# A change to a kernel

A Trainium2 kernel in raw Bass. Each change is traced through the code before it is run; then its result is given, and at the end why.

## The inputs

The reference program's inputs, by name, type and shape:

~~~text
L0_attn_x: float32 [2, 2048, 256]
L0_attn_Wq: float32 [2, 128, 256]
L0_attn_Wk: float32 [128, 256]
L0_attn_Wv: float32 [128, 256]
L0_attn_Wo: float32 [256, 256]
L0_ffn_Wg: float32 [256, 8]
L0_ffn_bg: float32 [8]
L0_ffn_Wt: float32 [256, 1]
L0_ffn_bt: float32 [1]
L0_ffn_W1: float32 [8, 256, 1024]
L0_ffn_b1: float32 [8, 1024]
L0_ffn_W2: float32 [8, 1024, 256]
L0_ffn_b2: float32 [8, 256]
L0_c: float32 [2, 256]
L0_wmod: float32 [256, 1536]
~~~

## The kernel

This version passes the check below. Parts that the changes do not touch are left out, as marked.

~~~python
from contextlib import ExitStack
import concourse.bass as bass
from concourse import mybir
F32 = mybir.dt.float32
F32R = mybir.dt.float32r
ALU = mybir.AluOpType
ACT = mybir.ActivationFunctionType
AX_X = mybir.AxisListType.X
P = 128
B, T, D = 2, 2048, 256
HS, NH = 128, 2
E, FF = 8, 1024
KD = D // P
NT = T // P
TILES = B * NT
FT = FF // P
UNIT = 4
UTOK = UNIT * P
UNITS = TILES // UNIT
QKV = (NH + 2) * HS
ROT = (NH + 1) * HS
SCALE = float(HS) ** -0.5
EPS = 1e-5
XS = 6
PT_SLOTS = 3
NG = E + 1
MAX_THRESHOLD = 0.125
GT = NT // 2
WO_STEPS = 7
G1_STEPS, G2_STEPS = 2, 12
PAIRS = 2
FS = FT // 2
GROUPS = B * E * PAIRS * FS
SLOTS = 4
SPLIT_STEPS = 12
def ok(t):
    return 0 <= t < NT
def groups_of(t):
    return (t + 2) // 2
def blocks_of(t, g):
    return range(2 * g, min(2 * g + 2, t + 1))
def chunks_of(t):
    return t // 4 + 1
def stages_by_kind():
    kinds = {k: [(k, t, 0) for t in range(NT)] for k in ("hT", "qkv", "rope", "rotT", "O", "Y", "gate")}
    kinds.update({k: [(k, s, 0) for s in range(-3, NT + 2)] for k in ("norm", "rstd", "xn")})
    kinds["wo"] = [("wo", 0, 0)]
    kinds.update({k: [(k, half, 0) for half in range(NT // GT)] for k in ("G1", "G2")})
    kinds["normT"] = [("normT", s, 0) for s in range(-2, NT + 3)]
    for k in ("S", "M", "E"):
        kinds[k] = [(k, t, 4 * h + c) for t in range(NT) for h in range(NH) for c in range(chunks_of(t))]
    kinds["N"] = [("N", t, h) for t in range(NT) for h in range(NH)]
    for k in ("T", "PV"):
        kinds[k] = [(k, t, g) for t in range(NT) for g in range(groups_of(t))]
    return kinds
STAGES = stages_by_kind()
AT = {stage: n + 1 for stages in STAGES.values() for n, stage in enumerate(stages)}
TOTAL = {kind: len(stages) for kind, stages in STAGES.items()}
# ... lines 59 to 64 left out
        after = [("rotT", t, 0, "DVE")]
# ... lines 66 to 121 left out
        before = [("hT", t + 1, 0, "POOL")]
# ... lines 123 to 126 left out
PATIENCE = {
# ... lines 128 to 134 left out
PASS_ON = 220
def order_stages(patience):
    queues, ends, free, orders = {}, {}, {}, {}
    for stages in STAGES.values():
        for stage in stages:
# ... lines 140 to 147 left out
    while heads:
        best = None
        for (engine, kind), i in heads.items():
# ... lines 151 to 159 left out
            if kind == "T" and engine in ("PE", "ACT") and i >= PT_SLOTS:
                after = after + [(*STAGES["PV"][i - PT_SLOTS], "PE")]
            if any(x not in ends for x in after):
                continue
            start = max([free[engine]] + [ends[x] + (PASS_ON if x[3] != engine else 60) for x in after
                                          if not (engine == "PE" and kind == "T" and x[0] == "PV")])
            rank = (start + patience[engine].get(kind, 0), start)
            if best is None or rank < best[0]:
                best = (rank, engine, kind, stage, start, length, bank)
        _, engine, kind, stage, start, length, bank = best
        ends[(*stage, engine)] = free[engine] = start + length
        orders[engine].append(stage)
        if bank:
# ... lines 173 to 178 left out
ORDER, _ = order_stages(PATIENCE)
def turns(kinds, banks):
    bank, before, last = {}, {}, [None] * banks
    for n, stage in enumerate(stage for stage in ORDER["PE"] if stage[0] in kinds):
        bank[stage], before[stage] = n % banks, last[n % banks]
        last[n % banks] = stage
    return bank, before
T_BANK, T_BEFORE = turns(("T", "normT"), 2)
_, M_BEFORE = turns(("qkv", "Y", "rotT"), 1)
def adaln_block(nc, x, wqkvT, woT, wgt, bgt, w1, b1, w2, b2, c, wmod, cos, sin, ident, mask, out):
    xf = x.rearrange("b (t p) d -> p (b t) d", p=P)
    of = out.rearrange("b (t p) d -> p (b t) d", p=P)
    x1_dram = nc.dram_tensor("x1_scratch", [P, TILES, D], F32).ap()
    gT_dram = nc.dram_tensor("gates_scratch", [B, E, T], F32).ap()
    outer = ExitStack()
    with outer:
        def sem(name):
            return outer.enter_context(nc.semaphore(name))
        def psum(name, shape):
            return outer.enter_context(nc.psum_tensor(name, shape, F32))
        def keep(name, shape, dt=F32):
            return outer.enter_context(nc.sbuf_tensor(name, shape, dt))
# ... lines 201 to 257 left out
        def load_weights(eng, q):
            e, f = q // FS % E, q % FS
            eng.dma_start(w1_raw[:, q % 2, :, :], w1[e].rearrange("(k p) n -> p k n", p=P)[
                :, :, f * 2 * P:(f + 1) * 2 * P]).then_inc(l_raw[q % 2], 16)
            eng.dma_start(w2_raw[:, q % 2, :, :], w2[e, f * 2 * P:(f + 1) * 2 * P, :].rearrange(
                "(i p) n -> p i n", p=P)).then_inc(l_raw[q % 2], 16)
# ... lines 264 to 292 left out
        def wait_alone(eng, *waits):
            waits = [(w, v if isinstance(v, int) else eng.to_reg(v)) for w, v in waits]
            eng.wait_ge(l_ident, 16)
            for w in waits:
                eng.wait_ge(*w)
        attention = ExitStack()
        with attention:
            def sb(name, shape, dt=F32):
                return attention.enter_context(nc.sbuf_tensor(name, shape, dt))
# ... lines 302 to 325 left out
            def h2_cols(b, t):
                return h2f[:, b, t // 8, :, t % 8 * P:(t % 8 + 1) * P]
# ... lines 328 to 337 left out
            def done(sem_, b, kind, t, g=0, times=1, minus=0):
                return (sem_, b * (TOTAL[kind] * times) + AT[kind, t, g] * times - minus)
            def batch_end(eng, b):
                wait_alone(eng, (act_hf, (b + 1) * TOTAL["normT"]),
                           (dve_G2, b * (NT // GT * G2_STEPS) + NT // GT * G2_STEPS),
                           (dve_x1, b * NT + NT))
            attention_block = ExitStack()
            block = attention_block.enter_context(nc.Block())
            def free_after(n):
                return max(t for t in range(NT) if t % XS == n % XS)
# ... lines 348 to 389 left out
            def x_loaded(b, t):
                per = len(range(t % XS, NT, XS))
                return s_x[t % XS], b * (per * 16) + (t // XS + 1) * 16
# ... lines 393 to 412 left out
                def m_bank_free(b, stage):
                    was = M_BEFORE[stage]
                    if was:
                        reader = {"qkv": act_V, "Y": dve_x1, "rotT": dve_rot}[was[0]]
                        pe.wait_ge(*done(reader, b, *was))
                def t_bank_free(b, stage):
                    was = T_BEFORE[stage]
                    if was:
                        pe.wait_ge(*done(dve_T if was[0] == "T" else act_hf, b, *was))
# ... lines 422 to 608 left out
                def step(ins):
                    made[0] += 1
                    ins.then_inc(s_pre_d, 1)
                    dve.wait_ge(s_pre_d, made[0])
# ... lines 613 to 674 left out
                            def step(ins, n):
                                ins.then_inc(dve_G2, 1)
                                dve.wait_ge(*done(dve_G2, b, "G2", t, 0, G2_STEPS, G2_STEPS - n))
# ... lines 678 to 745 left out
                            def step(ins, n):
                                ins.then_inc(dve_wo, 1)
                                dve.wait_ge(*done(dve_wo, b, "wo", 0, 0, WO_STEPS, WO_STEPS - n))
# ... lines 749 to 825 left out
        with mixture:
            def mx(name, shape, dt=F32):
                return mixture.enter_context(nc.sbuf_tensor(name, shape, dt))
# ... lines 829 to 848 left out
            def acc_of(b, p, u):
                return h2f[:, b, p, :, u * UTOK:(u + 1) * UTOK]
            def parts(n):
                return n // (E * PAIRS * FS), n // (PAIRS * FS) % E, n // FS % PAIRS, n % FS
            def slice_of(n):
                return n // (PAIRS * FS) * FS + n % FS
            A11, A12, A22, S1, S2, S3, S4 = range(7)
            B11, B21, B22, T1, T2, T3, T4 = range(7)
            MADE = ("c11", "c22", "c21", "c12")
            USED = ("c11", "c21", "c22", "c12")
            WHERE = {"c11": (0, 0), "c12": (0, 1), "c21": (1, 0), "c22": (1, 1)}
            def made(n, block):
                return n * 4 + MADE.index(block)
            def used(n, block):
                return n * 4 + USED.index(block)
            def adds_before(r):
                return r - PAIRS * (1 + r // (E * PAIRS))
            LAST = B * E * PAIRS - 1
            TURNS = ([(0, p, i) for p in range(PAIRS) for i in range(FS)]
                     + [(1, p, i) for p in (1, 0) for i in range(FS)])
            TURN_AT = {}
            for k in range(16):
                TURN_AT[GROUPS - 15 + k if k >= 8 else (E + 1) * PAIRS * FS + k] = k
            def turn_source(k):
                b, p, i = TURNS[k]
                r = LAST - PAIRS if (b, p) == (1, 1) else (b * E + E - 1) * PAIRS + p
                return b, p, i // 2, i % 2, r
            def slab_of(k):
                b, p, i = TURNS[k]
                v = (b * PAIRS + p) * 2 + i // 2
                return v, slabs[v % 4].rearrange("p t d -> p (t d)")[:, i % 2 * 2 * D:(i % 2 + 1) * 2 * D]
            with nc.Block() as block:
# ... lines 881 to 883 left out
                    def load_gates(r):
                        b, e, p = parts(r * FS)[0:3]
                        if e == 0 and p == 0:
                            sp.wait_ge(s_gT[b], NT * 16)
                        if r > 0:
                            sp.wait_ge(dve_evict, r * 4)
                        sp.dma_start(g_rows[:], gT_dram[b, e, p * 2 * UTOK:(p + 1) * 2 * UTOK].partition_broadcast(
                            P)).then_inc(l_g, 16)
                    def load_x1(v):
                        sp.dma_start(slabs[v % 4], x1_dram[:, v * UNIT:(v + 1) * UNIT, :]).then_inc(l_x1[v % 4], 16)
                    def store(v):
                        sp.wait_ge(pool_out, 2 * v + 2 if v < 4 else 2 * v + 6)
                        sp.dma_start(of[:, v * UNIT:(v + 1) * UNIT, :], slabs[v % 4]).then_inc(s_out[v % 4], 16)
                    def store_then_load(v):
                        store(v)
                        sp.wait_ge(s_out[v % 4], 16)
                        load_x1(v + 4)
# ... lines 901 to 933 left out
                    def product(n, bank, a, b_, start, stop):
                        p, slot = parts(n)[2], slice_of(n) % SLOTS
                        hi, lo = w1_hi[slot][:, a, :], w1_lo[slot][:, a, :]
                        nc.tensor.matmul(bank, hi, t_hi[p][:, b_, :], start=start, stop=False, skip_group_check=True)
                        nc.tensor.matmul(bank, hi, t_lo[p][:, b_, :], start=False, stop=False, skip_group_check=True)
                        nc.tensor.matmul(bank, lo, t_hi[p][:, b_, :], start=False, stop=stop,
                                         skip_group_check=True).then_inc(pe_prod, 1)
                    def tokens_ready(n, b_):
                        b, e, p, f = parts(n)
                        if e > 0 or f > 0:
                            return
                        if b == 0 and p == 0:
                            if b_ in (B11, B21, B22):
                                pe.wait_ge(t_raw, (B11, B21, B22).index(b_) + 1)
                            else:
                                pe.wait_ge(t_low, (T2, T3, T1, T4).index(b_) + 1)
                        else:
                            pe.wait_ge(pool_tlo, (2 * b + p) * 6)
# ... lines 952 to 971 left out
                    def turned(source, bank, tiles, made_by):
                        for i, t in enumerate(tiles):
                            for k in range(KD):
                                last = nc.tensor.transpose(bank[:, i * D + k * P:i * D + (k + 1) * P],
                                                           source[:, k, t * P:(t + 1) * P], ident_sb[:])
                        last.then_inc(made_by, 1)
                    def turn(n):
                        k = TURN_AT[n]
                        b, p, u, half, r = turn_source(k)
                        pe.wait_ge(dve_u2, min(n + 1, GROUPS))
                        pe.wait_ge(pool_acc if u else dve_acc, adds_before(r) + 1)
                        turned(acc_of(b, p, u), bank_b, (2 * half, 2 * half + 1), pe_turn)
# ... lines 984 to 1011 left out
                        if up:
                            tokens_ready(n, T1)
                            if n > 0:
                                pe.wait_ge(dve_c12, n)
                            product(n, bank_h, S1, T1, True, False)
                            tokens_ready(n, T4)
                            pe.wait_ge(dve_u3, n + 1)
                            product(n, bank_g, A22, T4, False, True)
                        if n in TURN_AT:
                            turn(n)
                        if n > 0:
                            down(n - 1, "c22")
                        if up:
                            tokens_ready(n, B22)
                            pe.wait_ge(dve_c22, n + 1)
                            product(n, bank_h, S4, B22, False, True)
                        else:
                            pe.wait_ge(dve_evict, LAST * 4 + 2)
                            for i, bank in enumerate((bank_a, bank_g)):
                                if i == 0:
                                    pe.wait_ge(act_hi, made(GROUPS - 1, "c11") + 1)
                                else:
                                    pe.wait_ge(dve_c21, GROUPS)
                                turned(y_sb, bank, (2 * i, 2 * i + 1), pe_fin)
                        if n > 0:
                            down(n - 1, "c12")
                    pe.wait_ge(dve_evict, LAST * 4 + 4)
                    pe.wait_ge(dve_c12, GROUPS)
                    turned(c_sb, bank_h, (0, 1), pe_fin)
                    pe.wait_ge(dve_turn, len(TURNS))
                    turned(c_sb, bank_b, (2, 3), pe_fin)
                @block.scalar
                def _(act):
                    h = h2f[:, 0, 0, :, :]
                    nc.scalar.activation(t_hi[0][:, B11, :], h[:, 0, 0:UTOK], ACT.Copy).then_inc(t_cast, 1)
                    nc.scalar.activation(t_hi[0][:, B21:B22 + 1, :], h[:, 1, :].rearrange("p (u n) -> p u n", u=2),
                                         ACT.Copy).then_inc(t_cast, 1)
                    for i, (m, part) in enumerate(((2, T2), (3, T3), (1, T1), (4, T4))):
                        act.wait_ge(t_sum, m)
                        nc.scalar.activation(t_hi[0][:, part, :], t_sums[:, part - T1, :],
                                             ACT.Copy).then_inc(t_cast, 1)
                    def hidden(n, name, source):
                        e, f = parts(n)[1], 2 * parts(n)[3] + WHERE[name][0]
                        m = made(n, name)
                        bias = b1_cols[:, e * FT + f:e * FT + f + 1]
                        if m >= 2:
                            act.wait_ge(dve_lo, m - 1)
                        nc.scalar.activation(g_sb[:, m % 2, :], source, ACT.Gelu_apprx_tanh, bias=bias).then_inc(act_g, 1)
                        if m >= 6:
                            before = m - 6
                            act.wait_ge(pe_down, used(before // 4, MADE[before % 4]) + 1)
                        nc.scalar.activation(h_hi[:, m % 6, :], source, ACT.Gelu_apprx_tanh, bias=bias).then_inc(act_hi, 1)
                    def cast_tokens(n):
                        b, e, p, f = parts(n + FS)
                        if n + FS >= GROUPS or e > 0 or f == FS - 1:
                            return
                        k = 2 * b + p - 1
                        x = h2f[:, b, p, :, :]
                        if f == 0:
                            if b > 0:
                                act.wait_ge(pe_prod, 7 * (n + FS - E * PAIRS * FS + (E - 1) * PAIRS * FS + FS))
                            nc.scalar.activation(t_hi[p][:, B11, :], x[:, 0, 0:UTOK], ACT.Copy).then_inc(act_traw, 1)
                            nc.scalar.activation(t_hi[p][:, B21:B22 + 1, :], x[:, 1, :].rearrange(
                                "p (u n) -> p u n", u=2), ACT.Copy).then_inc(act_traw, 1)
                        else:
                            for i, part in enumerate((T1, T3) if f == 1 else (T2, T4)):
                                act.wait_ge(dve_tsum, k * 4 + 2 * f + i - 1)
                                nc.scalar.activation(t_hi[p][:, part, :], t_sums[:, part - T1, :],
                                                     ACT.Copy).then_inc(act_tsum, 1)
                    for n in range(GROUPS):
                        b, e, p, f = parts(n)
                        act.wait_ge(pe_prod, 7 * n + 1)
                        if n > 0:
                            act.wait_ge(dve_c22, n)
                        nc.scalar.activation(p1_u3[:], bank_a, ACT.Copy).then_inc(act_p1, 1)
                        act.wait_ge(pe_prod, 7 * n + 3)
                        hidden(n, "c11", bank_a)
                        act.wait_ge(dve_c22, n + 1)
                        hidden(n, "c22", c_sb[:, 0, :])
                        act.wait_ge(dve_c21, n + 1)
                        hidden(n, "c21", c_sb[:, 1, :])
                        act.wait_ge(dve_c12, n + 1)
                        hidden(n, "c12", c_sb[:, 0, :])
                        cast_tokens(n)
                @block.vector
                def _(dve):
                    h = h2f[:, 0, 0, :, :]
                    t_f32 = lambda part: t_sums[:, part - T1, :]
                    nc.vector.tensor_tensor(t_f32(T1), h[:, 0, UTOK:2 * UTOK], h[:, 0, 0:UTOK],
                                            ALU.subtract).then_inc(t_sum, 1)
                    dve.wait_ge(t_sum, 1)
                    nc.vector.tensor_tensor(t_f32(T2), h[:, 1, UTOK:2 * UTOK], t_f32(T1),
                                            ALU.subtract).then_inc(t_sum, 1)
                    nc.vector.tensor_tensor(t_f32(T3), h[:, 1, UTOK:2 * UTOK], h[:, 0, UTOK:2 * UTOK],
                                            ALU.subtract).then_inc(t_sum, 1)
                    dve.wait_ge(t_sum, 2)
                    nc.vector.tensor_tensor(t_f32(T4), h[:, 1, 0:UTOK], t_f32(T2),
                                            ALU.subtract).then_inc(t_sum, 1)
                    dve.wait_ge(t_sum, 4)
                    for i, part in enumerate((T2, T3, T1, T4)):
                        dve.wait_ge(t_cast, 3 + i)
                        nc.vector.tensor_tensor(t_lo[0][:, part, :], t_f32(part), t_hi[0][:, part, :].bitcast(F32),
                                                ALU.subtract).then_inc(t_low, 1)
                    def low(n, name):
                        m = made(n, name)
                        dve.wait_ge(act_g, m + 1)
                        dve.wait_ge(act_hi, m + 1)
                        nc.vector.tensor_tensor(h_lo[:, m % 6, :], g_sb[:, m % 2, :], h_hi[:, m % 6, :].bitcast(F32),
                                                ALU.subtract).then_inc(dve_lo, 1)
                    def evict(n, u):
                        b, e, p, f = parts(n)
                        r = n // FS
                        dve.wait_ge(l_g, (r + 1) * 16)
                        if e > 0:
                            dve.wait_ge(pool_acc, adds_before(r))
                            dve.wait_ge(dve_acc, adds_before(r) + (u if r < LAST else 0))
                        elif b + p == 0:
                            dve.wait_ge(t_cast, 2)
                            dve.wait_ge(t_raw, 3)
                        else:
                            dve.wait_ge(pool_tlo, (2 * b + p) * 6)
                            dve.wait_ge(act_traw, (2 * b + p) * 2)
                        to = acc_of(b, p, u) if e == 0 else y_sb
                        if r == LAST and u == 1:
                            dve.wait_ge(act_hi, 4 * GROUPS)
                            to = c_sb
                        for k in range(KD):
                            if k == 0:
                                dve.wait_ge(pe_y, r * 2 + u + 1)
                            else:
                                dve.wait_ge(pe_down, used(n, "c21" if u == 0 else "c12") + 1)
                            nc.vector.scalar_tensor_tensor(to[:, k, :], y_banks[u][k], b2_cols[:, e, k:k + 1],
                                                           g_rows[:, u * UTOK:(u + 1) * UTOK], ALU.add,
                                                           ALU.mult).then_inc(dve_evict, 1)
                        if u == 0 and e > 0 and r < LAST:
                            acc = acc_of(b, p, 0)
                            dve.wait_ge(dve_evict, r * 4 + 2)
                            nc.vector.tensor_tensor(acc, acc, y_sb[:], ALU.add).then_inc(dve_acc, 1)
                    def scaled(to, bank, b, done_):
                        nc.vector.tensor_tensor(to.rearrange("p (t d) -> p t d", d=D),
                                                bank.rearrange("p (t d) -> p t d", d=D),
                                                out_gates[:, b:b + 1, D:2 * D].broadcast_to([P, 2, D]),
                                                ALU.mult).then_inc(done_, 1)
                    def turn(n):
                        k = TURN_AT[n]
                        dve.wait_ge(pe_turn, k + 1)
                        if k > 0:
                            dve.wait_ge(pool_out, k)
                        scaled(o_sb[:], bank_b, TURNS[k][0], dve_turn)
                    def sum_tokens(n):
                        b, e, p, f = parts(n + FS)
                        if n + FS >= GROUPS or e > 0 or f > 1:
                            return
                        k = 2 * b + p - 1
                        x = h2f[:, b, p, :, :]
                        part_of = lambda part: t_sums[:, part - T1, :]
                        if f == 0:
                            if k == 0:
                                dve.wait_ge(t_low, 4)
                            else:
                                dve.wait_ge(pool_tlo, 6 * k)
                            nc.vector.tensor_tensor(part_of(T1), x[:, 0, UTOK:2 * UTOK], x[:, 0, 0:UTOK],
                                                    ALU.subtract).then_inc(dve_tsum, 1)
                            nc.vector.tensor_tensor(part_of(T3), x[:, 1, UTOK:2 * UTOK], x[:, 0, UTOK:2 * UTOK],
                                                    ALU.subtract).then_inc(dve_tsum, 1)
                        else:
                            dve.wait_ge(dve_tsum, k * 4 + 1)
                            nc.vector.tensor_tensor(part_of(T2), x[:, 1, UTOK:2 * UTOK], part_of(T1),
                                                    ALU.subtract).then_inc(dve_tsum, 1)
                            dve.wait_ge(dve_tsum, k * 4 + 3)
                            nc.vector.tensor_tensor(part_of(T4), x[:, 1, 0:UTOK], part_of(T2),
                                                    ALU.subtract).then_inc(dve_tsum, 1)
                    dve.wait_ge(l_b2, 16)
                    for n in range(GROUPS + 1):
                        ups = n < GROUPS
                        ends = n % FS == 0 and n > 0
                        if 0 < n <= GROUPS:
                            low(n - 1, "c12")
                        if ups:
                            dve.wait_ge(act_p1, n + 1)
                            dve.wait_ge(pe_prod, 7 * n + 2)
                            if n > 0:
                                dve.wait_ge(dve_c12, n)
                            nc.vector.tensor_tensor(u2[:], bank_b, p1_u3[:], ALU.add).then_inc(dve_u2, 1)
                        if n > 1 and n % FS == 1:
                            evict(n - 2, 1)
                        if ups:
                            dve.wait_ge(dve_u2, n + 1)
                            dve.wait_ge(pe_prod, 7 * n + 4)
                            nc.vector.tensor_tensor(p1_u3[:], bank_g, u2[:], ALU.add).then_inc(dve_u3, 1)
                            low(n, "c11")
                            dve.wait_ge(dve_u3, n + 1)
                            dve.wait_ge(pe_prod, 7 * n + 5)
                            if n > 0:
                                dve.wait_ge(act_hi, made(n - 1, "c12") + 1)
                            nc.vector.tensor_tensor(c_sb[:, 0, :], bank_h, p1_u3[:], ALU.add).then_inc(dve_c22, 1)
                            dve.wait_ge(pe_prod, 7 * n + 6)
                            if n > 0:
                                dve.wait_ge(act_hi, made(n - 1, "c21") + 1)
                            nc.vector.tensor_tensor(c_sb[:, 1, :], bank_g, u2[:], ALU.add).then_inc(dve_c21, 1)
                        if ends:
                            evict(n - 1, 0)
                        if ups:
                            dve.wait_ge(pe_prod, 7 * n + 7)
                            dve.wait_ge(act_hi, made(n, "c22") + 1)
                            nc.vector.tensor_tensor(c_sb[:, 0, :], bank_h, u2[:], ALU.add).then_inc(dve_c12, 1)
                        if ups:
                            if n in TURN_AT:
                                turn(n)
                            low(n, "c22")
                            low(n, "c21")
                            sum_tokens(n)
                    turn(GROUPS)
                    dve.wait_ge(dve_c22, GROUPS)
                    dve.wait_ge(dve_c12, GROUPS)
                    for i, (to, bank) in enumerate(((p1_u3[:], bank_a), (u2[:], bank_g))):
                        dve.wait_ge(pe_fin, i + 1)
                        scaled(to, bank, B - 1, dve_fin)
                    evict(GROUPS - 1, 1)
                    dve.wait_ge(dve_lo, 4 * GROUPS)
                    for i, (to, bank) in enumerate(((g_sb[:, 0, :], bank_h), (g_sb[:, 1, :], bank_b))):
                        dve.wait_ge(pe_fin, i + 3)
                        scaled(to, bank, B - 1, dve_fin)
                    dve.wait_ge(dve_fin, 4)
                    dve.wait_ge(pool_out, len(TURNS))
                    tile = slabs[3].rearrange("p t d -> p (t d)")[:, 2 * D:4 * D]
                    nc.vector.tensor_tensor(tile, tile, g_sb[:, 1, :], ALU.add).then_inc(dve_out, 1)
                @block.gpsimd
                def _(pool):
                    h = h2f[:, 0, 0, :, :]
                    for i, (part, k, u) in enumerate(((B11, 0, 0), (B21, 1, 0), (B22, 1, 1))):
                        pool.wait_ge(t_cast, 1 if part == B11 else 2)
                        nc.gpsimd.tensor_tensor(t_lo[0][:, part, :], h[:, k, u * UTOK:(u + 1) * UTOK],
                                                t_hi[0][:, part, :].bitcast(F32), ALU.subtract).then_inc(t_raw, 1)
                    def tokens(b, p):
                        x = h2f[:, b, p, :, :]
                        k = 2 * b + p - 1
                        hi, lo = t_hi[p], t_lo[p]
                        pool.wait_ge(act_traw, 2 * k + 2)
                        nc.gpsimd.tensor_tensor(lo[:, B11, :], x[:, 0, 0:UTOK], hi[:, B11, :].bitcast(F32),
                                                ALU.subtract).then_inc(pool_tlo, 1)
                        nc.gpsimd.tensor_tensor(lo[:, B21:B22 + 1, :], x[:, 1, :].rearrange("p (u n) -> p u n", u=2),
                                                hi[:, B21:B22 + 1, :].bitcast(F32), ALU.subtract).then_inc(pool_tlo, 1)
                        for i, part in enumerate((T1, T3, T2, T4)):
                            pool.wait_ge(act_tsum, 4 * k + i + 1)
                            if part != T4:
                                pool.wait_ge(dve_tsum, 4 * k + (4 if part == T2 else 3))
                            nc.gpsimd.tensor_tensor(lo[:, part, :], t_sums[:, part - T1, :],
                                                    hi[:, part, :].bitcast(F32), ALU.subtract).then_inc(pool_tlo, 1)
                    def split(q):
                        if q >= SLOTS:
                            before = q - SLOTS
                            n = before // FS * (PAIRS * FS) + FS + before % FS
                            pool.wait_ge(pe_down, 4 * (n + 1))
                        split_weights(pool, q, w1_hi[q % SLOTS], w1_lo[q % SLOTS], w2_both[q % SLOTS])
                    def add(r):
                        b, e, p = parts(r * FS)[0:3]
                        if e == 0:
                            return
                        acc = acc_of(b, p, 1)
                        pool.wait_ge(dve_evict, r * 4 + 4)
                        if e > 1:
                            pool.wait_ge(pool_acc, adds_before(r - PAIRS) + 1)
                        nc.gpsimd.tensor_tensor(acc, acc, y_sb[:], ALU.add).then_inc(pool_acc, 1)
                    def turn(k):
                        v, tile = slab_of(k)
                        pool.wait_ge(dve_turn, k + 1)
                        pool.wait_ge(l_x1[v % 4], (v // 4 + 1) * 16)
                        nc.gpsimd.tensor_tensor(tile, tile, o_sb[:], ALU.add).then_inc(pool_out, 1)
                    split(2)
                    split(3)
                    for n in range(GROUPS + 1):
                        if n > 1 and n % FS == 1:
                            add((n - 2) // FS)
                        j, i = divmod(n - 6, PAIRS * FS)
                        if n >= 6 and i < FS and j * FS + FS + i < B * E * FS:
                            split(j * FS + FS + i)
                        for b, p in ((0, 1), (1, 0), (1, 1)):
                            if n == (b * E * PAIRS + p) * FS - 2:
                                tokens(b, p)
                        if n in TURN_AT:
                            turn(TURN_AT[n])
                    for i, source in enumerate((p1_u3[:], u2[:], g_sb[:, 0, :])):
                        tile = slabs[2 + i // 2].rearrange("p t d -> p (t d)")[:, i % 2 * 2 * D:(i % 2 + 1) * 2 * D]
                        pool.wait_ge(dve_fin, i + 1)
                        pool.wait_ge(pool_out, len(TURNS))
                        nc.gpsimd.tensor_tensor(tile, tile, source, ALU.add).then_inc(pool_fin, 1)
def kernel(L0_attn_x, L0_attn_Wq, L0_attn_Wk, L0_attn_Wv, L0_attn_Wo, L0_ffn_Wg, L0_ffn_bg, L0_ffn_Wt, L0_ffn_bt,
           L0_ffn_W1, L0_ffn_b1, L0_ffn_W2, L0_ffn_b2, L0_c, L0_wmod):
    import numpy as np
    import concourse.bacc as bacc
    from concourse.bass_utils import run_bass_kernel_spmd
    A = np.asarray
    order = np.r_[0:HS:2, 1:HS:2]
    heads = [A(L0_attn_Wq)[0][order], A(L0_attn_Wq)[1][order], A(L0_attn_Wk)[order], A(L0_attn_Wv)]
    theta = np.float32(10000.0) ** (np.float32(-2.0) * np.arange(0, HS, 2, dtype=np.float32) / np.float32(HS))
    angles = np.arange(T, dtype=np.float32)[:, None] * theta.astype(np.float32)[None, :]
    rows = np.arange(P)
    mask = np.where(rows[None, :] > rows[:, None], np.float32(-2.0 ** 127), np.float32(0))
    arrays = {
        "x": A(L0_attn_x),
        "wqkvT": np.concatenate(heads, axis=0).T,
        "woT": A(L0_attn_Wo).T,
        "wgt": np.concatenate([A(L0_ffn_Wg), A(L0_ffn_Wt)], axis=1),
        "bgt": np.concatenate([A(L0_ffn_bg), A(L0_ffn_bt)]),
        "w1": A(L0_ffn_W1),
        "b1": A(L0_ffn_b1).reshape(E * FT, P).T,
        "w2": A(L0_ffn_W2),
        "b2": A(L0_ffn_b2),
        "c": A(L0_c).reshape(B, KD, P).transpose(2, 1, 0),
        "wmod": A(L0_wmod),
        "cos": np.cos(angles.astype(np.float64)).astype(np.float32),
        "sin": np.sin(angles.astype(np.float64)).astype(np.float32),
        "ident": np.eye(P, dtype=np.float32),
        "mask": mask.astype(np.float32),
    }
    arrays = {f"{n}_dram": np.ascontiguousarray(a) for n, a in arrays.items()}
    nc = bacc.Bacc("TRN2", target_bir_lowering=False, num_devices=1)
    args = [nc.dram_tensor(n, a.shape, mybir.dt.from_np(a.dtype), kind="ExternalInput").ap()
            for n, a in arrays.items()]
    args.append(nc.dram_tensor("out_dram", (B, T, D), F32, kind="ExternalOutput").ap())
    adaln_block(nc, *args)
    r = run_bass_kernel_spmd(nc, [arrays], core_ids=[0])
    return r.results[0]["out_dram"]
~~~

## The check

Each version is built for the chip and then run in the instruction-level simulator with its race detector on. The run must end, and the outputs must be finite and agree with the reference within bounds. A version can fail by a data race, a semaphore race, a deadlock, NaN or inf, wrong values, a read of memory that it has not written, or a refusal by the build. The simulator fills memory that was never written with NaN and refuses most reads of bytes that still belong to an earlier tile. The race detector takes semaphore waits and drains, with what follows from them, as order. Queue order serves between TensorE's matmuls and transposes, except in the row-tile case below; on another engine it does not order a compute instruction's write after an earlier compute instruction's read, whatever the distance. It also counts as data races, when nothing orders them, two engines on one PSUM bank and 32-partition quadrant, reads included; two matmuls from different row tiles of one tiling mode into one bank and quadrant; and two Pool instructions in which different Q7 cores both read or both write the same 16 partitions, the cores being counted from each operand's start partition. A wait on an engine's compute instruction covers its earlier compute instructions. Most reads of SBUF or PSUM bytes last written under another tensor's name are refused, padding included.

## Change 1, to the kernel above

~~~diff
--- before.py
+++ after.py
@@ -1209,8 +1209,6 @@
                             if n > 0:
                                 dve.wait_ge(act_hi, made(n - 1, "c21") + 1)
                             nc.vector.tensor_tensor(c_sb[:, 1, :], bank_g, u2[:], ALU.add).then_inc(dve_c21, 1)
-                        if ends:
-                            evict(n - 1, 0)
                         if ups:
                             dve.wait_ge(pe_prod, 7 * n + 7)
                             dve.wait_ge(act_hi, made(n, "c22") + 1)
~~~

### Trace

1. The diff has one hunk, in the vector block's loop `for n in range(GROUPS + 1)`. It removes `if ends: evict(n - 1, 0)`. This touches y_banks[0] (read), g_rows and b2_cols (read), acc_of(b, p, 0) and y_sb (write), the semaphores dve_evict and dve_acc (increments), and waits on l_g, pool_acc, dve_acc, t_cast, t_raw, pool_tlo, act_traw, pe_y, pe_down and dve_evict. The variable `ends` becomes unused.

2. Constants: FS = FT // 2 = 4, GROUPS = 2*8*2*4 = 128, LAST = 31. `ends` held at n = 4, 8, ..., 128, so 32 calls disappear, one per round r. The remaining calls are `evict(n - 2, 1)` at n = 5, 9, ..., 125 (31 calls) and `evict(GROUPS - 1, 1)` after the loop.

3. Counts of dve_evict. Each call runs `for k in range(KD)` with KD = 2, and each pass ends in `.then_inc(dve_evict, 1)`. Before, a round gave 2 for u = 0 and 2 for u = 1, hence 4 per round and 128 in total. Now a round gives 2, and the most that can be reached is 64. dve_acc is incremented only inside `if u == 0 and e > 0 and r < LAST`, so in the printed code it stays at 0.

4. Do the printed consumers still expect 4 per round? load_gates has `sp.wait_ge(dve_evict, r * 4)` for r > 0. Pool's add has `pool.wait_ge(dve_evict, r * 4 + 4)`. PE has `pe.wait_ge(dve_evict, LAST * 4 + 2)` = 126 and later `LAST * 4 + 4` = 128. No constant was changed, so 126 is above the reachable 64.

5. First trips on DVE. At n = 0 to 3 nothing of evict ran before either, so those trips are unchanged. At n = 4 the removed call would have brought dve_evict to 2. Now it remains 0, and DVE goes on to c12, low and the later steps of that trip, needing pe_prod and act_hi.

6. At n = 5, evict(3, 1) has r = 0: it waits l_g 16, t_cast 2, t_raw 3, pe_y 2 and pe_down used(3, "c12") + 1 = 16. If all are met, dve_evict becomes 2. Any wait on dve_evict in PE's down lies in left-out lines; whether PE stalls there sooner is not needed.

7. At n = 9, evict(7, 1) has r = 1 and waits `l_g` at (1 + 1) * 16 = 32. The second 16 comes from load_gates(1), whose DMA is issued only after dve_evict reaches 4. The value is 2, and the next increment is inside the very evict call that waits for l_g. SP waits for DVE and DVE waits for SP. The cycle closes with printed lines alone.

8. Could a race appear before the stall? The removed block's waits might have ordered later DVE writes. low writes h_lo[m % 6] only after `act_hi` m + 1, and ACT's h_hi write waits `pe_down` for m - 6 with used(...) + 1, so PE's earlier reads of that slot remain covered. c_sb writes keep their act_hi waits; p1_u3 writes by ACT keep dve_c22.

9. t_sums in sum_tokens(0): the write waits `t_low` 4, and each t_low instruction follows `t_cast` 3 + i, so ACT's and DVE's reads are covered. The T2 and T4 writes at n = 1 come after the same wait. None of these relied on evict(3, 0).

10. evict(3, 1) writes acc_of(0, 0, 1), which overlaps h2f read by ACT and Pool for the first tokens; its own t_cast 2 and t_raw 3 waits remain. DVE's own t_sum reads of h are covered by `dve.wait_ge(t_sum, 4)`. y_banks[0] loses a reader, which adds no conflicting access. PE's overwrite of it in round 1 is in unseen lines of down, but there is no longer a DVE read to race with.

11. Could Pool proceed wrongly? add(0) and add(1) return for e = 0. add(2) would wait for dve_evict 12, which is not reached since DVE is stuck in round 1. g_rows is not overwritten, because load_gates(1) never issues. No missing accumulation reaches an output, since PE's first `turn` waits on `dve_acc`, which stays at 0, and the final transposes need 126.

12. Weighing: the missing u = 0 half would give wrong values if the run ended, but it cannot end. The stall at r = 1, or earlier if down waits on dve_evict, is certain on every schedule, and no earlier race shows in the printed lines. The forecast is that the run hangs with SP waiting for dve_evict 4 and DVE unable to pass l_g 32.

Verdict before the run: it deadlocks (chance of passing: 1 in 100).

### Result

The version deadlocked.

~~~text
DeadlockException: Deadlock detected!
simulate(): machine quiescent with 40 timeline(s) still parked — deadlock:
  core 0 I-16991: parked on SemWait { wait: SyncWait { sync_type: semaphore, id: 195, ant_name: Some("dve_c12"), wait_mode: sem_ge_imm, wait_value: Some(6), wait_reg: None }, receive_overhead_ns: 4 }
  core 0 I-20015: parked on SemWait { wait: SyncWait { sync_type: semaphore, id: 185, ant_name: Some("pe_prod"), wait_mode: sem_ge_imm, wait_value: Some(42), wait_reg: None }, receive_overhead_ns: 11 }
  core 0 I-23917: parked on SemWait { wait: SyncWait { sync_type: semaphore, id: 186, ant_name: Some("pe_down"), wait_mode: sem_ge_imm, wait_value: Some(20), wait_reg: None }, receive_overhead_ns: 8 }
  core 0 I-9056: parked on SemWait { wait: SyncWait { sync_type: semaphore, id: 197, ant_name: Some("dve_evict"), wait_mode: sem_ge_imm, wait_value: Some(4), wait_reg: None }, receive_overhead_ns: 0 }
  core 0 I-9640: parked on SemWait { wait: SyncWait { sync_type: semaphore, id: 197, ant_name: Some("dve_evict"), wait_mode: sem_ge_imm, wait_value: Some(3), wait_reg: None }, receive_overhead_ns: 29 }
[cut]
~~~

## Why change 1 failed

Another version passed the same check. Against the failing version:

~~~diff
--- before.py
+++ after.py
@@ -1218,6 +1218,9 @@
                                 turn(n)
                             low(n, "c22")
                             low(n, "c21")
+                        if ends:
+                            evict(n - 1, 0)
+                        if ups:
                             sum_tokens(n)
                     turn(GROUPS)
                     dve.wait_ge(dve_c22, GROUPS)
~~~

The removed `evict(n - 1, 0)` supplied two of the four `dve_evict` increments per round, and the waiters still count four. In the failing version round 0 gives only 2, from `evict(3, 1)` at n = 5.

The message matches that trip. After that evict, DVE likely parks on `pe_prod` 42 (7 * 5 + 7), the c12 wait of n = 5. The wait for `dve_evict` 3 is likely PE's, in the left-out `down`, which runs for group 4 before the product that makes 42. PE needs the third evict increment; DVE needs PE's product before it can go further. The others likely follow: ACT on `dve_c12` 6, Pool in `split(4)` on `pe_down` 20, and SP in `load_gates(1)` on `dve_evict` 4.

The deciding rule comes from the code: a `wait_ge` needs reachable increments that add up to at least its value. The repair's `if ends:` and `evict(n - 1, 0)`, now after `low(n, "c21")`, restore four per round, the missing u = 0 output and the accumulate that increments `dve_acc`. This cures the fault. The moved place still comes before `evict(n - 2, 1)` of the next trip. In the first kernel the same call stood before the c12 add. A chip would hang too, by the code: no other printed instruction increments `dve_evict`.

The trace in hindsight. The forecast was right. Steps 3 and 4 decided it: 2 increments per round against consumers that count 4.

Step 12 is false in "DVE unable to pass l_g 32": the dump has `pe_prod` 42, DVE's wait at n = 5, so it never reached `evict(7, 1)` at n = 9. Step 7's "SP waits for DVE and DVE waits for SP" is a sound obstacle in the code, but not the cycle that formed; the cycle was likely PE on `dve_evict` 3 and DVE on `pe_prod` 42.

Steps 6 and 12 left an earlier stall in `down` open, a left-out part; the result settles that doubt in favour of the earlier stall. The wrong values named in step 12 as masked are absent from the passing version, which evicts u = 0 again.

To carry over. When a call that increments a counting semaphore is removed from a loop, recount its increments per round against every waiter's value, and look for the first waiter short of them, which may come earlier than the first one found.
